# Three attention layers with feed-forward, linear and hyperbolic steps between

A Trainium2 kernel in raw Bass, and a series of changes to it. Each change is traced through the code, then its result is given.

The kernel runs three attention layers, "A", "B" and "C", with projection, feed-forward, linear and hyperbolic steps between them, in the order of `PROGRAM`. PE forms the products in PSUM banks, ACT takes exponentials and copies, DVE does maxima, norms and residuals, GPSIMD masks and splits operands, and SP issues the DMAs. For each layer, `plan` and `merge` build the step lists `first`, `stage` and `last`, and PE, DVE and SP each walk those lists. Score steps use a ring of 3 banks and 3 sets of `PT`, while max, mtr and otr steps share counted slots. All order between engines comes from semaphores such as `slot_free`, `pv_done`, `exp_done` and `a_free`.

## The inputs

The reference program's inputs, by name, type and shape:

~~~text
L0_attn_a_x: float32 [1, 2048, 256]
L0_attn_a_Wq: float32 [256, 256]
L0_attn_a_Wk: float32 [256, 256]
L0_attn_a_Wv: float32 [256, 256]
L0_attn_a_Wo: float32 [256, 256]
L0_attn_b_Wq: float32 [256, 256]
L0_attn_b_Wk: float32 [256, 256]
L0_attn_b_Wv: float32 [256, 256]
L0_attn_b_Wo: float32 [256, 256]
L0_ffn_w_gate: float32 [1024, 256]
L0_ffn_w_up: float32 [1024, 256]
L0_ffn_w_down: float32 [256, 1024]
L1_attn_a_W_attn: float32 [256, 768]
L1_attn_a_W_proj: float32 [256, 256]
L1_attn_a_lambda_q1: float32 [256]
L1_attn_a_lambda_k1: float32 [256]
L1_attn_a_lambda_q2: float32 [256]
L1_attn_a_lambda_k2: float32 [256]
L1_attn_b_Wkv: float32 [256, 64]
L1_attn_b_Wkup: float32 [64, 256]
L1_attn_b_Wvup: float32 [64, 256]
L1_attn_b_Wq: float32 [256, 256]
L1_attn_b_Wqr: float32 [256, 64]
L1_attn_b_Wkr: float32 [64, 64]
L1_attn_b_Wo: float32 [256, 256]
L1_ffn_weight: float32 [256, 256]
L1_ffn_scale: float32 [256]
~~~

## The kernel

This version passes the check below. Parts that the changes do not touch are left out, as marked.

~~~python
from contextlib import ExitStack
import numpy as np
import concourse.bass as bass
from concourse import mybir
F32 = mybir.dt.float32
BF16 = mybir.dt.bfloat16
I32 = mybir.dt.int32
ALU = mybir.AluOpType
ACT = mybir.ActivationFunctionType
AX = mybir.AxisListType
P = 128
T, D, HID = 2048, 256, 1024
H, DH = 16, 16
NB = T // P
CH = 512
NC = T // CH
BPC = CH // P
KD = D // P
HG = 4
NG = H // HG
W1 = 1024
PARTS = 3
SROWS = 6 * DH
MROW = SROWS
KROWS = SROWS + PARTS
ROPE = 64
LATENT = 64
LN_EPS = 1e-5
EPS = 1e-7
LOWEST = -3.0e38
LAMBDA_INIT = 0.2
DIFF_SCALE = (D // H // 2) ** -0.5
MAX_NORM = 0.99
LAG = 2
SETS = 3
RING2 = 3
class Count:
    def __init__(self, base=0):
        self.base, self.k = base, 0
    def next(self):
        self.k += 1
        return self.base + self.k
class Layer:
# ... lines 44 to 93 left out
    def diagonal(self, u):
        kind, c, sb, off = self.units[u]
        return self.causal and kind == "s" and sb >= BPC * c
    def plan(self):
        width = lambda u: (CH - self.units[u][3]) / CH
        ones, chunk_end = [], {}
        for n, (j, tb, i, s0, w, diag) in enumerate(self.jobs):
            for x in range(0, w, CH):
                ones.append((min(CH, w - x) / CH + (0.2 if x + CH >= w else 0), ("max", n, x // CH)))
            if n + 1 == len(self.jobs) or self.jobs[n + 1][1] // BPC > tb // BPC:
                c = tb // BPC
                ones += [(0.5, ("neg", c)), (2.0, ("mtr", c))]
                chunk_end[c] = sum(x[0] for x in ones)
        total = sum(x[0] for x in ones)
        twos = []
        for u in range(self.n_unit + LAG):
            if u < self.n_unit and self.units[u][0] != "m":
                r = 4 if self.rope else 1
                if u in self.added:
                    r = 0.2
                twos += [(r * width(u), ("score", u, j)) for j in range(HG)]
            if u >= LAG:
                k = u - LAG
                twos.append((4.3 * width(k) if self.units[k][0] == "s" else 6.0, ("pv", k)))
        whole = sum(x[0] for x in twos)
        start, run = {}, 0.0
        for cost, step in twos:
            if step[0] == "score" and step[1] in self.chunk_first and step[2] == 0:
                start[self.chunk_first.index(step[1])] = run / whole
            run += cost
# ... lines 124 to 128 left out
        slots = lambda k: sum(s[0] == "mtr" or (s[0] == "max" and s[2] == 0) for _, s in ones[:k])
        while slots(n_lead) % 2 or (ones[n_lead][1][0] == "max" and ones[n_lead][1][2] > 0) or ones[n_lead][1][0] == "mtr":
            n_lead += 1
        self.first = [s + (0,) for _, s in ones[:n_lead]]
        def merge(ahead):
            steps, late, run, given, at = [], [], 0.0, 0.0, 0
            for cost, step in twos:
                while at < len(ahead) and (given < (run + cost / 2) / whole * total or late):
                    if late and not (ahead[at][1][0] == "max" and ahead[at][1][2] > 0):
                        break
                    given += ahead[at][0]
                    steps.append(ahead[at][1])
                    at += 1
                if late and late[0][0] <= run:
                    steps.append(late.pop(0)[1])
                steps.append(step)
                run += cost
                if step[0] == "pv" and step[1] in self.chunk_last:
                    c = self.chunk_last.index(step[1])
                    steps.append(("save", c))
                    late.append((run + 6.0, ("otr", c)))
            steps += [s for _, s in ahead[at:]]
            return steps + [s for _, s in late]
        rest = [(x, s + (0,)) for x, s in ones[n_lead:]]
        self.stage = merge(rest + [(x, s + (1,)) for x, s in ones[:n_lead]])
        self.last = merge(rest)
KEPT = 8
AR_RING = 3
AR_OUT = 4
MARGIN = 0.04
CHAIN_NEG = 4
CHAIN_OUT = 1
def build(nc, a, out):
    nc.disable_value_cache = True
    ctx = ExitStack()
    with ctx:
        def sb(name, shape, dt=F32):
            return ctx.enter_context(nc.sbuf_tensor(name, shape, dt))
        def sem(name):
            return ctx.enter_context(nc.semaphore(name))
        X = sb("X", [P, NB, D])
        HT = sb("HT", [P, NC, KD, CH])
        ON = HT[:].rearrange("p c k t -> p (c k t)").rearrange("p (b d) -> p b d", d=D)
        VALL = sb("VALL", [P, NB, D])
        VG = sb("VG", [P, NB, HG, 2 * DH])
        QF = sb("QF", [P, 2 * HG * T // 2])
        KF = sb("KF", [P, 2 * HG * T // 2])
        QS = QF[:].bitcast(BF16)
        KS = KF[:].bitcast(BF16)
        PF = sb("PF", [P, SETS * HG * CH])
        PT = PF[:].rearrange("p (u j t) -> p u j t", u=SETS, j=HG)
        WA = sb("WA", [P, 6144])
        WB = sb("WB", [P, 4096])
        WC = sb("WC", [P, 3072])
        MASKS = sb("MASKS", [P, 2, W1], BF16)
        JUNK = sb("JUNK", [P, W1], BF16)
        OS = sb("OS", [P, CH])
        IDF = sb("IDF", [P, P])
        IDB = sb("IDB", [P, P], BF16)
        ONE = sb("ONE", [P, 1])
        ONESEL = sb("ONESEL", [P, P], BF16)
        MP = sb("MP", [P, 2, NC, HG, BPC])
        MX = sb("MX", [P, 2, HG, BPC])
        NM = sb("NM", [P, HG, PARTS, BPC], BF16)
        MR = sb("MR", [P, P], BF16)
        RZ = sb("RZ", [P, BPC, HG])
        ST = sb("ST", [P, BPC, 6])
        MV = sb("MV", [P, BPC, 2])
        NW = sb("NW", [P, 8, BPC])
        LAM = sb("LAM", [P, 8])
        QSC = sb("QSC", [P, 1])
        SEL = sb("SEL", [P, 2])
        PS = ctx.enter_context(nc.psum_tensor("PS", [P, 8 * CH], F32))
        bank = lambda b, n=CH, o=0: PS[:, b * CH + o:b * CH + o + n]
        GT = QF[:, 0:4096].rearrange("p (m t) -> p m t", t=CH)
        LNH = QF[:, 4096:6144].rearrange("p (x b d) -> p x b d", x=2, d=D)
        OT = QF[:, 6144:8192].rearrange("p (x k t) -> p x k t", x=2, k=KD)
        TH = PF[:, 0:1024].rearrange("p (x t) -> p x t", x=2)
        TA = PF[:, 1024:2048].rearrange("p (x t) -> p x t", x=2)
        Y2 = PF[:, 2048:3072].rearrange("p (b d) -> p b d", d=D)
        CUM = PF[:, 2048:4096].rearrange("p (x k t) -> p x k t", x=2, k=KD)
        CKV = PF[0:LATENT, 3072:4096].rearrange("p (x t) -> p x t", x=2)
        VH = PF[:, 4096:5120].rearrange("p (k t) -> p k t", k=KD)
        VS = PF[:, 5120:6144].rearrange("p (x t) -> p x t", x=2)
        STG = PF[:, 4096:5632].bitcast(BF16).rearrange("p (x i t) -> p x i t", x=2, i=PARTS)
        COS = KF[0:ROPE, 4096:4096 + T]
        SIN = KF[0:ROPE, 4096 + T:4096 + 2 * T]
        RA = WA[0:ROPE, 5120:6144].rearrange("p (x t) -> p x t", x=2)
        WGT = WA[:, 0:2048].rearrange("p (k m) -> p k m", k=KD)
        WUT = WA[:, 2048:4096].rearrange("p (k m) -> p k m", k=KD)
        WDT = WA[:, 4096:6144].rearrange("p (m d) -> p m d", d=D)
        sq = lambda w, o: w[:, o:o + KD * D].rearrange("p (k n) -> p k n", k=KD)
        W0 = {x: sq(WB, 512 * i) for i, x in enumerate(("q", "k", "v", "o"))}
        WL = {x: sq(WB, 2048 + 512 * i) for i, x in enumerate(("q", "k", "v", "o"))}
        WAT = WB[:, 0:1536].rearrange("p (k n) -> p k n", k=KD)
        W1A = {"q": sq(WB, 1536), "k": sq(WB, 2048), "v": WAT[:, :, 2 * D:3 * D], "o": sq(WB, 2560)}
        FG = WC[:, 0:2048].rearrange("p (b j d) -> p b j d", b=NB, j=HG)
        W2 = {"q": sq(WC, 0), "o": sq(WC, 512)}
        WN = sq(WC, 1024)
        SCALE = WC[:, 1536:1792]
        WKV = WC[:, 1792:1920].rearrange("p (k n) -> p k n", k=KD)
        WQR = [WC[:, 1920 + 128 * i:2048 + 128 * i].rearrange("p (k n) -> p k n", k=KD) for i in range(2)]
        WKR = [WC[0:LATENT, 2176 + 64 * i:2240 + 64 * i] for i in range(2)]
        WKUP = WC[0:LATENT, 2304:2560]
        WVUP = WC[0:LATENT, 2560:2816]
        RS = WA[:, 0:5120].bitcast(BF16).rearrange("p (i t) -> p i t", t=T)
        AR = [WA[:, 5120:6144], WC[:, 1792:2816], MASKS[:].rearrange("p i s -> p (i s)").bitcast(F32)]
        ARK = WB[:, 0:KEPT * CH].rearrange("p (n t) -> p n t", n=KEPT)
        ARS = PF[:, 0:AR_OUT * W1].rearrange("p (n s) -> p n s", n=AR_OUT)
        ROPE_Q, ROPE_K = (0, 1, 2), (3, 3, 4)
        NAT = {"gate": QF[:, 0:2048].rearrange("p (m d) -> p m d", d=D),
               "up": QF[:, 2048:4096].rearrange("p (m d) -> p m d", d=D),
               "down": QF[:, 6144:8192].rearrange("p (r m) -> p r m", r=KD)}
        NATL = {x: PF[:, 2048 + 512 * i:2048 + 512 * (i + 1)].rearrange("p (e d) -> p e d", e=KD) for i, x in enumerate(("q", "k", "v", "o"))}
        LV = WC[:, 2048:3072].rearrange("p (i d) -> p i d", d=D)
        L0 = Layer("a", True, True, False, sem)
        L1 = Layer("b", False, False, False, sem)
        L2 = Layer("c", True, False, True, sem)
        scr = {(L.name, w): nc.dram_tensor(f"parts_{L.name}_{w}", (PARTS, D, T), BF16, kind="Internal").ap()
               for L in (L0, L1, L2) for w in "qk"}
        scr_ar = nc.dram_tensor("rope_scores", (NB, P, T), F32, kind="Internal").ap()
        scr_r = {w: nc.dram_tensor(f"rope_parts_{w}", (PARTS, ROPE, T), BF16, kind="Internal").ap() for w in "qk"}
        x_in = sem("x_in")
        x_ins = [x_in] + [sem(f"x_in{c}") for c in range(1, NC)]
        w_nat_in = sem("w_nat_in")
        w0_in = sem("w0_in")
        w1_in = sem("w1_in")
# ... lines 256 to 270 left out
        lam_dots, lam_exp, lam_done = sem("lam_dots"), sem("lam_exp"), sem("lam_done")
        perm_done = sem("perm_done")
        l1w_free = sem("l1w_free")
        out_dma = sem("out_dma")
        vc = sem("vc")
        x_done = sem("x_done")
        ar_out = [sem(f"ar_out{i}") for i in range(AR_OUT)]
        ar_in = [sem(f"ar_in{i}") for i in range(AR_RING)]
        att = {"A": L0, "B": L1, "C": L2}
        def each(*kinds):
            return [(k, c) for k in kinds for c in range(NC)]
        def wave(*kinds):
            return [(kinds[i], c) for t in range(2 * len(kinds) + NC) for i in range(len(kinds)) for c in [t - 2 * i] if 0 <= c < NC]
        start = wave("in", "p0")
        start.insert(start.index(("p0", 0)) + 1, ("wt", 0))
        PROGRAM = [("in", start), ("A", None), ("", wave("o0", "ffn", "lin", "ffn") + each("p1")), ("B", None),
                   ("", wave("o1", "hyp", "p2") + each("ar")), ("C", None), ("", wave("o2", "hypout"))]
        HAS_NORM = {"in", "o0", "ffn", "lin", "o1", "hyp", "o2"}
        OUTW = {"o0": W0["o"], "o1": W1A["o"], "o2": W2["o"], "lin": WL["o"]}
        PROJ = {"p0": (L0, W0, T ** -0.5), "p1": (L1, W1A, None), "p2": (L2, W2, (DH + ROPE) ** -0.5)}
        N_TRANSPOSED = 16
        BANKS = {"in": (0, 0), "wt": (0, N_TRANSPOSED), "p0": (4, 2), "p1": (4, 2), "p2": (8, 3), "o0": (2, 2), "o1": (2, 2), "o2": (2, 2),
                 "ffn": (18, 0), "lin": (6, 2), "hyp": (2, 0), "hypout": (2, 0)}
        ar_banks = lambda c: (BPC * (c + 1), sum(L2.units[u][1] == c for u in L2.added))
        D_COUNT, A_COUNT, HT_AT = {}, {}, []
        d_total, a_total = 0, 0
        for kind, steps in PROGRAM:
            if steps is None:
                D_COUNT[kind], A_COUNT[kind] = d_total, a_total
                continue
            pending = False
            for i, (k, c) in enumerate(steps):
# ... lines 303 to 306 left out
                if k == "wt":
                    wt_done = a_total
                if pending:
                    a_total += KD
                    HT_AT.append(a_total)
                pending = k in HAS_NORM
        L_KEY = {"a": "A", "b": "B", "c": "C"}
        block = ctx.enter_context(nc.Block())
        STACK_DMAS = 16 * 12
        ROW_DMAS = 16 * HG
        PARTS_ORDER = [("q", 0), ("q", 1), ("k", 0), ("k", 1)]
        N_CONST = 8
        passed = {n: sem(f"passed_{n}") for n in ("sp", "pool", "dve")}
        def settled(name, engine):
            engine.sem_inc(passed[name], 1)
        @block.sync
        def _(sp):
# ... lines 324 to 334 left out
            for i, x in enumerate(("lq1", "lk1", "lq2", "lk2")):
                sp.dma_start(LV[:, i, :], a[x].partition_broadcast(P)).then_inc(lam_in, 16)
            sp.dma_start(SEL[:], a["rows"]).then_inc(lam_in, 16)
            parts = Count()
            parts_at = {}
            def parts_to_dram(dst, rows):
                n = parts.next() - 1
                sp.wait_ge(parts_ready, n + 1)
                sp.dma_start(dst, STG[0:rows, n % 2, :, :]).then_inc(parts_out[n % 2], 16)
            def project(kind, c):
                L = PROJ[kind][0]
                t = slice(c * CH, (c + 1) * CH)
                for w, e in PARTS_ORDER:
                    parts_to_dram(scr[L.name, w][:, e * P:(e + 1) * P, t].rearrange("i f t -> f i t"), P)
                if L.rope:
                    for w in "qk":
                        parts_to_dram(scr_r[w][:, :, t].rearrange("i f t -> f i t"), ROPE)
                parts_at[L.name, c] = parts.k
                if (kind, c) == ("p0", 1):
                    sp.wait_ge(a_free, wt_done)
                if c > 0:
                    load_chunk(L, c - 1)
            def load_stacks(L, group, parity, t=slice(0, T)):
                def rows(w, i):
                    x = scr[L.name, w][i, bass.ds(group * (HG * DH), HG * DH), t]
                    return x.rearrange("(j d) t -> d j t", d=DH)
                for dst, w, order in ((QS, "q", (0, 0, 0, 1, 1, 2)), (KS, "k", (0, 1, 2, 0, 1, 0))):
                    for n, i in enumerate(order):
                        x = dst[n * DH:(n + 1) * DH, bass.ds(parity * (HG * T), HG * T)]
                        sp.dma_start(x.rearrange("d (j t) -> d j t", j=HG)[:, :, t], rows(w, i)).then_inc(L.stack_in, 16)
            def load_chunk(L, c):
                for i in range(2):
                    sp.wait_ge(parts_out[i], 16 * ((parts_at[L.name, c] + 1 - i) // 2))
                if c > 0:
                    sp.wait_ge(L.stack_in, c * STACK_DMAS)
                load_stacks(L, 0, 0, slice(c * CH, (c + 1) * CH))
            def max_rows(L, parity, c, ring):
                sp.wait_ge(L.slot_free, ring)
                settled("sp", sp)
                n = PARTS * BPC
                for j in range(HG):
                    dst = QS[MROW:KROWS, bass.ds(parity * (HG * T) + (j * T + c * CH), CH)]
                    sp.dma_start(dst.rearrange("i (n t) -> i n t", t=P), MR[j * n:(j + 1) * n, :]).then_inc(L.max_rows_in, 16)
            def ar_load(L, n):
                tb, i, s0, w = L.tiles[n]
                sp.dma_start(AR[n % AR_RING][:, 0:w], scr_ar[tb, :, s0:s0 + w]).then_inc(ar_in[n % AR_RING], 16)
            def rows_of(L, steps, group, base, more=True):
                ring = 0
                for step in steps:
                    if step[0] in ("mtr", "otr") or (step[0] == "max" and step[2] == 0):
                        ring += 1
                    if step[0] == "mtr":
                        max_rows(L, (group + step[2]) & 1, step[1], base + ring)
                    if L.rope and step[0] == "max" and L.jobs[step[1]][0] == HG - 1 and (step[2] + 1) * CH >= L.jobs[step[1]][4]:
                        n = step[1] // HG + AR_RING
                        if more or n < len(L.tiles):
                            sp.wait_ge(L.slot_free, base + ring)
                            settled("sp", sp)
                            ar_load(L, n % len(L.tiles))
            def rope_tiles(L, c, d0):
                if c == 0:
                    load_chunk(L, NC - 1)
                    rq, rk = scr_r["q"], scr_r["k"]
                    for i, (top, bottom) in enumerate(((rq[0], rq[0]), (rq[1], rq[1]), (rq[0], rq[2]), (rk[0], rk[1]), (rk[2], rk[0]))):
                        sp.dma_start(RS[0:ROPE, i, :], top).then_inc(L.rope_in, 16)
                        sp.dma_start(RS[ROPE:P, i, :], bottom).then_inc(L.rope_in, 16)
                for n, (tb, i, s0, w) in enumerate(L.tiles):
                    if tb // BPC == c:
                        d0 += (w + CH - 1) // CH
                        sp.wait_ge(d_free, d0)
                        sp.dma_start(scr_ar[tb, :, s0:s0 + w], ARS[:, n % AR_OUT, 0:w]).then_inc(ar_out[n % AR_OUT], 16)
            def attention(L):
                if not L.rope:
                    load_chunk(L, NC - 1)
                sp.wait_ge(L.stack_in, NC * STACK_DMAS)
                load_stacks(L, 1, 1)
                if L.rope:
                    for i in range(AR_OUT):
                        sp.wait_ge(ar_out[i], 16 * len(L.tiles[i::AR_OUT]))
                    for n in range(AR_RING):
                        ar_load(L, n)
                rows_of(L, L.first, 0, 0)
                with sp.Fori(0, NG - 2) as g:
                    rows_of(L, L.stage, g, g * L.r_stage + L.r_first)
                    sp.wait_ge(L.pv_done, (g + 1) * L.n_unit)
                    sp.wait_ge(L.stack_in, (g + (NC + 1)) * STACK_DMAS)
                    settled("sp", sp)
                    load_stacks(L, g + 2, g & 1)
                g = NG - 2
                rows_of(L, L.stage, g, g * L.r_stage + L.r_first)
                rows_of(L, L.last, g + 1, (g + 1) * L.r_stage + L.r_first, more=False)
            for kind, steps in PROGRAM:
                if steps is None:
                    attention(att[kind])
                    if kind == "A":
                        sp.wait_ge(L0.pv_done, NG * L0.n_unit)
                        for dst, src in ((W2["q"], km(a["L1b_q"])), (W2["o"], km(a["L1b_o"])), (WN, km(a["hyp_w"])),
                                         (SCALE, a["hyp_scale"].partition_broadcast(P)),
# ... lines 433 to 443 left out
                for k, c, d0, a0 in steps:
# ... lines 445 to 448 left out
                    if (k, c) == ("p2", 0):
                        sp.wait_ge(L1.pv_done, NG * L1.n_unit)
                        sp.dma_start(COS, a["cos"]).then_inc(rope_tab_in, 16)
                        sp.dma_start(SIN, a["sin"]).then_inc(rope_tab_in, 16)
                    if k in PROJ:
                        project(k, c)
                    if k == "ar":
                        rope_tiles(L2, c, d0)
                    if k == "hypout":
                        sp.wait_ge(x_done, c + 1)
                        ov = out.rearrange("o (b p) d -> p (o b) d", p=P)
                        sp.dma_start(ov[:, BPC * c:BPC * (c + 1), :], X[:, BPC * c:BPC * (c + 1), :]).then_inc(out_dma, 16)
            sp.wait_ge(out_dma, 16 * NC)
        @block.gpsimd
        def _(pool):
            g_ = nc.gpsimd
            order = Count()
            def link(ins):
                ins.then_inc(gp, 1)
                pool.wait_ge(gp, order.next())
            consts = Count()
            def constant(ins):
                ins.then_inc(const_ready, 1)
                pool.wait_ge(const_ready, consts.next())
            link(g_.memset(IDF[:], 0.0))
            link(g_.affine_select(out=IDF[:], in_=IDF[:], compare_op=ALU.not_equal, fill=1.0, base=0,
# ... lines 475 to 483 left out
            constant(g_.memset(VG[:, :, :, DH:2 * DH], 1.0))
            constant(g_.memset(FG[:, NB - 1, :, :], 0.0))
            constant(g_.memset(KS[MROW:KROWS, :], 1.0))
            parts = Count()
            def split(rows):
                n = parts.next() - 1
                pool.wait_ge(middle_ready, n + 1)
                g_.tensor_tensor(STG[0:rows, n % 2, 2, :], TA[0:rows, n % 2, :], STG[0:rows, n % 2, 1, :], ALU.subtract)\
                    .then_inc(parts_ready, 1)
            def stage(L, g):
                chain = Count(g * (NB - 1))
                quarter = NB // 4
                for i in range(4):
                    b = slice(quarter * i, quarter * (i + 1))
                    src = VALL[:, b, bass.ds(g * (HG * DH), HG * DH)].rearrange("p b (j d) -> p b j d", d=DH)
                    g_.tensor_copy(VG[:, b, :, 0:DH], src).then_inc(L.v_ready, 1)
                for step in L.stage:
                    if step[0] != "score":
                        continue
                    _, u, j = step
                    kind, c, sb_, off = L.units[u]
                    if L.diagonal(u):
                        tile = PT[:, u % SETS, j, off:off + P]
                        pool.wait_ge(L.exp_done, g * L.n_exp + (L.exp_no[u] + j + 1))
                        settled("pool", pool)
                        g_.affine_select(out=tile, in_=tile, compare_op=ALU.is_ge, fill=0.0, base=0,
                                         pattern=[[1, P]], channel_multiplier=-1).then_inc(L.mask_done, 1)
                    if kind == "e":
                        if c == 0 and j == 0:
                            pool.wait_ge(L.v_ready, g * 4 + 4)
                            for b in range(NB - 2, -1, -1):
                                g_.tensor_tensor(FG[:, b], FG[:, b + 1], VG[:, b + 1], ALU.add).then_inc(L.suffix_ready, 1)
                                pool.wait_ge(L.suffix_ready, chain.next())
                        m = u + 1
                        if m >= SETS and j == 0:
                            pool.wait_ge(L.pv_done, g * L.n_unit + (m - SETS + 1))
                        pool.wait_ge(L.exp_done, g * L.n_exp + (L.exp_no[u] + j + 1))
                        settled("pool", pool)
                        v = lambda s: PT[:, s, j, :].rearrange("p (b t) -> p b t", t=P)
                        g_.affine_select(out=v(m % SETS), in_=v(u % SETS), compare_op=ALU.is_ge, fill=0.0, base=-1,
                                         pattern=[[0, BPC], [-1, P]], channel_multiplier=1).then_inc(L.mask_done, 1)
                pool.wait_ge(L.pv_done, (g + 1) * L.n_unit)
            for kind, steps in PROGRAM:
                if steps is None:
                    L = att[kind]
                    pool.wait_ge(a_free, A_COUNT[kind])
                    with pool.Fori(0, NG) as g:
                        stage(L, g)
                    continue
                for k, c, d0, a0 in steps:
                    if (k, c) == ("p1", 0):
                        pool.wait_ge(w1_in, 32)
                        half = D // 2
                        for n, w in enumerate(("q", "k")):
# ... lines 538 to 550 left out
        def _(pe):
            mm = nc.tensor.matmul
            nd, na = Count(), Count()
            def d_bank():
                n = nd.next() - 1
                if n >= 4:
                    pe.wait_ge(d_free, n - 3)
                return n % 4
            def a_bank():
                n = na.next() - 1
                if n >= 4:
                    pe.wait_ge(a_free, n - 3)
                return 4 + n % 4
            def over_k(dst, left, right, n=KD):
                for k in range(n):
                    ins = mm(dst, left(k), right(k), start=k == 0, stop=k == n - 1)
                return ins
            def rope_product(dst, left, l0, m, right, r0, n, start=True):
                for r in range(3):
                    ins = mm(dst, RS[:, left[r], l0:l0 + m], RS[:, right[r], r0:r0 + n], start=start and r == 0, stop=r == 2)
                return ins
# ... lines 572 to 590 left out
            def norm_transposes(n):
                pe.wait_ge(norm_ready, n + 1)
                for k in range(KD):
                    b = a_bank()
                    for i in range(BPC):
                        ins = nc.tensor.transpose(bank(b, P, i * P), LNH[:, n % 2, i, k * P:(k + 1) * P], IDF[:])
                    ins.then_inc(a_ready, 1)
            def token_major(left, right, n_k, ring, ready, wide=2):
                for h in range(BPC // 2):
                    b = ring()
                    for i in range(2):
                        ins = over_k(bank(b, D, i * D), lambda k: left(k, 2 * h + i), right, n_k)
                    ins.then_inc(ready, 1)
            def main(k, c, d0, a0):
# ... lines 605 to 611 left out
                if k in ("p0", "p1"):
                    L, W, _ = PROJ[k]
# ... lines 614 to 621 left out
                if k == "p2":
                    L, W, _ = PROJ[k]
# ... lines 624 to 682 left out
            def max_piece(L, n, x, slot, off):
                j, tb, i, s0, w, diag = L.jobs[n]
                s0, width = s0 + x * CH, min(CH, w - x * CH)
                ins = mm(bank(slot + x, width), QS[0:SROWS, off + j * T + tb * P:off + j * T + (tb + 1) * P],
                         KS[0:SROWS, off + j * T + s0:off + j * T + s0 + width], start=True, stop=True)
                if (x + 1) * CH >= w:
                    ins.then_inc(L.slot_ready, 1)
            def attention_steps(L, steps, group, base):
                ring = Count(base)
                for step in steps:
# ... lines 693 to 734 left out
                    if step[0] == "pv":
# ... lines 736 to 751 left out
                        for i, (t0, t1) in enumerate(pieces):
                            for j in range(HG):
                                V = VG[:, sb_, j, :] if kind == "s" else (FG if kind == "e" else VG)[:, BPC * c + i, j, :]
# ... lines 755 to 757 left out
            def attention(L):
                pe.wait_ge(d_free, D_COUNT[L_KEY[L.name]])
                pe.wait_ge(a_free, A_COUNT[L_KEY[L.name]])
                pe.wait_ge(const_ready, N_CONST)
                attention_steps(L, L.first, 0, 0)
                for g in range(NG - 1):
                    attention_steps(L, L.stage, g, g * L.r_stage + L.r_first)
                g = NG - 1
                attention_steps(L, L.last, g, g * L.r_stage + L.r_first)
                pe.wait_ge(L.slot_free, NG * L.r_stage)
                pe.wait_ge(L.out_saved, NG * NC)
# ... lines 769 to 789 left out
        def _(act):
# ... lines 791 to 793 left out
            def take(dst, src_of, scale=1.0, rows=P):
                n = na.next() - 1
                act.wait_ge(a_ready, n + 1)
                src = src_of(4 + n % 4)
                if scale == 1.0:
                    return sc.copy(dst, src)
                return sc.mul(dst, src, scale)
            def weight_copies():
                for w in (WGT, WUT):
                    for k in range(KD):
                        for m in range(2):
                            take(w[:, k, m * CH:(m + 1) * CH], bank).then_inc(a_free, 1)
                for m in range(4):
                    take(WDT[:, 2 * m:2 * m + 2, :], lambda b: bank(b).rearrange("p (m d) -> p m d", d=D)).then_inc(a_free, 1)
                for w in ("q", "k", "v", "o"):
                    take(WL[w], lambda b: bank(b).rearrange("p (k e) -> p k e", k=KD)).then_inc(a_free, 1)
            def main(k, c, d0, a0):
                if k == "wt":
                    weight_copies()
                if k == "lin":
                    for e in range(KD):
                        n = c_v.next()
                        if n > 2:
                            act.wait_ge(v_used, n - 2)
                        take(VS[:, n % 2, :], bank).then_inc(a_free, 1)
                if k in ("o0", "o1", "o2"):
                    for kk in range(KD):
                        take(OT[:, c % 2, kk, :], bank, 1.0 - LAMBDA_INIT if k == "o1" else 1.0).then_inc(a_free, 1)
                if k == "p2":
                    take(CKV[:, c % 2, :], lambda b: bank(b)[0:LATENT]).then_inc(a_free, 1)
                if k in ("p0", "p1", "p2"):
                    for _ in PARTS_ORDER:
# ... lines 826 to 829 left out
                    for h in range(2):
                        b0 = BPC * c + 2 * h
                        take(VALL[:, b0:b0 + 2, :], lambda b: bank(b).rearrange("p (b d) -> p b d", d=D)).then_inc(a_free, 1)
                if k == "ffn":
                    for m in range(HID // P):
                        n = c_tanh.next()
                        act.wait_ge(d_ready, d0 + 2 * m + 1)
                        if n > 2:
                            act.wait_ge(d_free, gates[n - 3])
                        gates.append(d0 + 2 * m + 1)
                        sc.activation(TH[:, n % 2, :], bank((d0 + 2 * m) % 4), ACT.Tanh, scale=0.5).then_inc(tanh_ready, 1)
                if k == "ar":
                    for u, n in L2.added.items():
                        if L2.units[u][1] == c:
                            take(ARK[:, n, :], bank).then_inc(a_free, 1)
                if k in ("hyp", "hypout"):
                    act.wait_ge(n2_ready, c_n2.next())
                    sc.activation(NW[:, 5, :], NW[:, 4, :], ACT.Tanh).then_inc(n2_tanh, 1)
            parts = Count()
            def middle_part(rows):
                n = parts.next() - 1
                act.wait_ge(split_ready, n + 1)
                sc.copy(STG[0:rows, n % 2, 1, :], TA[0:rows, n % 2, :]).then_inc(middle_ready, 1)
            def norm_copies(c):
                for k in range(KD):
                    take(HT[:, c, k, :], bank).then_inc(a_free, 1)
            gates = []
            for kind, steps in PROGRAM:
                if steps is None:
                    L = att[kind]
                    if kind == "A":
                        act.wait_ge(lam_dots, 1)
                        sc.activation(LAM[:, 2:4], LAM[:, 4:6], ACT.Exp).then_inc(lam_exp, 1)
                    if L.rope:
                        for i in range(AR_OUT):
                            act.wait_ge(ar_out[i], 16 * len(L.tiles[i::AR_OUT]))
                    with act.Fori(0, NG) as g:
                        for u in L.exps:
                            for j in range(HG):
                                n = L.exp_no[u] + j
                                off = L.units[u][3]
                                if u in L.added:
                                    act.wait_ge(L.rope_added, g * (HG * len(L.added)) + (HG * L.added[u] + j + 1))
                                else:
                                    act.wait_ge(L.score_ready, g * L.n_exp + (n + 1))
                                if j == 0 and u >= SETS:
                                    act.wait_ge(L.pv_done, g * L.n_unit + (u - SETS + 1))
                                if j == 0 and u >= SETS and L.units[u - SETS][0] == "e":
                                    act.wait_ge(L.mask_done, g * L.n_mask + (L.mask_no[u - SETS + 1] + HG))
                                sc.activation(PT[:, u % SETS, j, off:CH], bank(4 + n % RING2, CH - off), ACT.Exp).then_inc(L.exp_done, 1)
                    continue
# ... lines 881 to 887 left out
        def _(dve):
# ... lines 889 to 892 left out
            def link(*ins):
                for i in ins:
                    i.then_inc(vc, 1)
                    order.k += 1
                dve.wait_ge(vc, order.k)
            def bank_in():
                n = nd.next() - 1
                dve.wait_ge(d_ready, n + 1)
                return n % 4
            def rsqrt(dst, src, tmp):
                link(v.tensor_scalar(dst.bitcast(I32), src.bitcast(I32), 1, None, ALU.logical_shift_right))
                link(v.tensor_scalar(dst.bitcast(I32), dst.bitcast(I32), -1.0, float(0x5F3759DF), ALU.mult, ALU.add))
                for _ in range(4):
                    link(v.scalar_tensor_tensor(out=tmp, in0=dst, scalar=-0.5, in1=src, op0=ALU.mult, op1=ALU.mult))
                    link(v.tensor_tensor(tmp, tmp, dst, ALU.mult))
                    link(v.scalar_tensor_tensor(out=dst, in0=tmp, scalar=1.5, in1=dst, op0=ALU.add, op1=ALU.mult))
# ... lines 909 to 921 left out
            def residual(c):
                for h in range(2):
                    b = bank_in()
                    x = X[:, BPC * c + 2 * h:BPC * c + 2 * h + 2, :]
                    ins = v.tensor_tensor(x, bank(b).rearrange("p (b d) -> p b d", d=D), x, ALU.add)
                    ins.then_inc(d_free, 1)
                    order_x(ins)
            def order_x(ins):
                dve.wait_ge(d_free, nd.k)
            def parts(rows, n):
                if n >= 2:
                    dve.wait_ge(parts_out[n % 2], 16 * (n // 2))
                link(v.tensor_copy(STG[0:rows, n % 2, 0, :], TH[0:rows, n % 2, :]))
                v.tensor_tensor(TA[0:rows, n % 2, :], TH[0:rows, n % 2, :], STG[0:rows, n % 2, 0, :], ALU.subtract)\
                    .then_inc(split_ready, 1)
            def main(k, c, d0, a0):
                if k in PROJ:
# ... lines 939 to 962 left out
                                v.scalar_tensor_tensor(out=RA[:, i, :], in0=bank(b)[0:ROPE], scalar=s, in1=tab[:, t],
                                                       op0=ALU.mult, op1=ALU.mult).then_inc(d_free, 1)
                            dve.wait_ge(d_free, nd.k)
                            link(v.tensor_tensor(TH[0:ROPE, n % 2, :], RA[:, 0, :], RA[:, 1, :], ALU.add))
                            parts(ROPE, n)
                if k in ("o0", "o1", "o2"):
                    residual(c)
                if k == "ffn":
                    for m in range(HID // P):
                        n = c_tanh.next()
                        bg = bank_in()
                        dve.wait_ge(tanh_ready, n)
                        v.scalar_tensor_tensor(out=TA[:, n % 2, :], in0=TH[:, n % 2, :], scalar=1.0, in1=bank(bg),
                                               op0=ALU.add, op1=ALU.mult).then_inc(d_free, 1)
                        dve.wait_ge(d_free, nd.k)
                        bu = bank_in()
# ... lines 979 to 981 left out
                if k == "lin":
                    for e in range(KD):
                        b = bank_in()
                        n = KD * c + e + 1
                        dve.wait_ge(a_free, a0 + e + 1)
                        v.tensor_tensor(TA[:, n % 2, :], bank(b), VS[:, n % 2, :], ALU.mult).then_inc(d_free, 1)
                        dve.wait_ge(d_free, nd.k)
                        init = 0.0 if c == 0 else CUM[:, (c + 1) % 2, e, CH - 1:CH]
# ... lines 990 to 1047 left out
            def attention_steps(L, steps, group, base, chain_base):
                ring, chain = Count(base), Count(chain_base)
                def clink(ins):
                    ins.then_inc(L.chain, 1)
                    dve.wait_ge(L.chain, chain.next())
                for step in steps:
# ... lines 1054 to 1058 left out
                    if step[0] == "max" and (step[2] + 1) * CH >= L.jobs[step[1]][4]:
# ... lines 1060 to 1063 left out
                        if L.rope:
# ... lines 1065 to 1067 left out
                            if j == 0:
                                dve.wait_ge(ar_in[a % AR_RING], 16 * ((group + step[3]) * (len(L.tiles) // AR_RING) + a // AR_RING + 1))
                            ins = v.tensor_tensor_reduce(out=JUNK[:, 0:w], in0=src, in1=AR[a % AR_RING][:, 0:w], scale=1.0,
                                                         scalar=LOWEST, op0=ALU.add, op1=ALU.max, accum_out=dst)
# ... lines 1072 to 1080 left out
                        ins.then_inc(L.slot_free, 1)
                    if step[0] == "score" and step[1] in L.added:
                        _, u, j = step
                        e = L.exp_no[u] + j
                        dve.wait_ge(L.score_ready, group * L.n_exp + e + 1)
                        b = bank(4 + e % RING2)
                        v.tensor_tensor(b, b, ARK[:, L.added[u], :], ALU.add).then_inc(L.rope_added, 1)
                    if step[0] == "neg":
                        c = step[1]
                        dve.wait_ge(L.slot_free, base + ring.k)
                        clink(v.tensor_tensor(MX[:, 0], MP[:, 0, c], MP[:, 1, c], ALU.max))
                        clink(v.tensor_scalar(NM[:, :, 0], MX[:, 0], -1.0, None, ALU.mult))
                        clink(v.scalar_tensor_tensor(out=MX[:, 1], in0=MX[:, 0], scalar=-1.0, in1=NM[:, :, 0],
# ... lines 1094 to 1096 left out
                    if step[0] == "mtr":
# ... lines 1098 to 1100 left out
                        rows = PARTS * HG * BPC
                        v.tensor_copy(MR[0:rows, :], bank(slot).bitcast(BF16)[0:rows, 0:P]).then_inc(L.slot_free, 1)
                    if step[0] == "save":
                        dve.wait_ge(L.pv_done, group * L.n_unit + (L.chunk_last[step[1]] + 1))
# ... lines 1105 to 1113 left out
            def lambdas():
# ... lines 1115 to 1122 left out
                v.scalar_tensor_tensor(out=QSC[:], in0=SEL[:, 1:2], scalar=LAM[:, 6:7], in1=LAM[:, 7:8], op0=ALU.mult,
                                       op1=ALU.add).then_inc(lam_done, 1)
            def attention(L):
                link(v.memset(MP[:], LOWEST))
                if L.rope:
                    dve.wait_ge(a_free, A_COUNT[L_KEY[L.name]])
                attention_steps(L, L.first, 0, 0, 0)
                for g in range(NG - 1):
                    attention_steps(L, L.stage, g, g * L.r_stage + L.r_first, g * L.chain_stage + L.chain_first)
                g = NG - 1
                attention_steps(L, L.last, g, g * L.r_stage + L.r_first, g * L.chain_stage + L.chain_first)
# ... lines 1134 to 1148 left out
_NAMES = {"x": "L0_attn_a_x", "L0a_q": "L0_attn_a_Wq", "L0a_k": "L0_attn_a_Wk", "L0a_v": "L0_attn_a_Wv", "L0a_o": "L0_attn_a_Wo",
# ... lines 1150 to 1155 left out
def _shape_constants():
    inv = (1.0 / np.power(np.float32(10000.0), np.arange(0, ROPE, 2, dtype=np.float32) / np.float32(ROPE))).astype(np.float32)
    angle = np.outer(inv, np.arange(T, dtype=np.float32)).astype(np.float32)
    cos, sin = np.cos(angle).astype(np.float32), np.sin(angle).astype(np.float32)
    first = (np.arange(P) % DH < DH // 2).astype(np.float32)
    return {"cos": np.concatenate([cos, cos]), "sin": np.concatenate([-sin, sin]), "rows": np.stack([first, 1 - first], 1)}
def kernel(**inputs):
    import concourse.bacc as bacc
    from concourse.bass_utils import run_bass_kernel_spmd
    nc = bacc.Bacc("TRN2", target_bir_lowering=False, num_devices=1)
    given = {k: np.ascontiguousarray(inputs[n]) for k, n in _NAMES.items()}
    given.update(_shape_constants())
    arrays = {f"in_{k}": np.ascontiguousarray(x) for k, x in given.items()}
    aps = {k: nc.dram_tensor(f"in_{k}", x.shape, mybir.dt.from_np(x.dtype), kind="ExternalInput").ap() for k, x in given.items()}
    out = nc.dram_tensor("out_0", (1, T, D), F32, kind="ExternalOutput").ap()
    build(nc, aps, out)
    return run_bass_kernel_spmd(nc, [arrays], core_ids=[0]).results[0]["out_0"]
~~~

## The check

Each version is built for the chip and then run in the instruction-level simulator with its race detector on. The run must end, and the outputs must be finite and agree with the reference within bounds. A version can fail by a data race (a PSUM bank conflict among them), a semaphore race, a deadlock, NaN or inf, wrong values, a read of memory that it has not written, or a refusal by the build. The simulator fills memory that was never written with NaN and refuses most reads of bytes that still belong to an earlier tile.

## Change 1, to the kernel above

This one passes the check and is taken as given; some later changes start from it.

~~~diff
--- before.py
+++ after.py
@@ -114,7 +114,8 @@
                 twos += [(r * width(u), ("score", u, j)) for j in range(HG)]
             if u >= LAG:
                 k = u - LAG
-                twos.append((4.3 * width(k) if self.units[k][0] == "s" else 6.0, ("pv", k)))
+                at = len(twos) - 2 if twos[-1][1][:2] == ("score", u) else len(twos)
+                twos.insert(at, (4.3 * width(k) if self.units[k][0] == "s" else 6.0, ("pv", k)))
         whole = sum(x[0] for x in twos)
         start, run = {}, 0.0
         for cost, step in twos:
@@ -152,7 +153,7 @@
         rest = [(x, s + (0,)) for x, s in ones[n_lead:]]
         self.stage = merge(rest + [(x, s + (1,)) for x, s in ones[:n_lead]])
         self.last = merge(rest)
-KEPT = 8
+KEPT = 16
 AR_RING = 3
 AR_OUT = 4
 MARGIN = 0.04
@@ -233,7 +234,8 @@
         WVUP = WC[0:LATENT, 2560:2816]
         RS = WA[:, 0:5120].bitcast(BF16).rearrange("p (i t) -> p i t", t=T)
         AR = [WA[:, 5120:6144], WC[:, 1792:2816], MASKS[:].rearrange("p i s -> p (i s)").bitcast(F32)]
-        ARK = WB[:, 0:KEPT * CH].rearrange("p (n t) -> p n t", n=KEPT)
+        XT = X[:].rearrange("p b d -> p (b d)")
+        ARK = [w[:, n * CH:(n + 1) * CH] for w in (WB, XT) for n in range(KEPT // 2)]
         ARS = PF[:, 0:AR_OUT * W1].rearrange("p (n s) -> p n s", n=AR_OUT)
         ROPE_Q, ROPE_K = (0, 1, 2), (3, 3, 4)
         NAT = {"gate": QF[:, 0:2048].rearrange("p (m d) -> p m d", d=D),
@@ -246,6 +248,7 @@
         L2 = Layer("c", True, False, True, sem)
         scr = {(L.name, w): nc.dram_tensor(f"parts_{L.name}_{w}", (PARTS, D, T), BF16, kind="Internal").ap()
                for L in (L0, L1, L2) for w in "qk"}
+        scr_x = nc.dram_tensor("residual", (P, NB, D), F32, kind="Internal").ap()
         scr_ar = nc.dram_tensor("rope_scores", (NB, P, T), F32, kind="Internal").ap()
         scr_r = {w: nc.dram_tensor(f"rope_parts_{w}", (PARTS, ROPE, T), BF16, kind="Internal").ap() for w in "qk"}
         x_in = sem("x_in")
@@ -274,6 +277,7 @@
         out_dma = sem("out_dma")
         vc = sem("vc")
         x_done = sem("x_done")
+        x_out, x_back = sem("x_out"), sem("x_back")
         ar_out = [sem(f"ar_out{i}") for i in range(AR_OUT)]
         ar_in = [sem(f"ar_in{i}") for i in range(AR_RING)]
         att = {"A": L0, "B": L1, "C": L2}
@@ -293,6 +297,7 @@
                  "ffn": (18, 0), "lin": (6, 2), "hyp": (2, 0), "hypout": (2, 0)}
         ar_banks = lambda c: (BPC * (c + 1), sum(L2.units[u][1] == c for u in L2.added))
         D_COUNT, A_COUNT, HT_AT = {}, {}, []
+        NORM_OF = {}
         d_total, a_total = 0, 0
         for kind, steps in PROGRAM:
             if steps is None:
@@ -310,6 +315,8 @@
                     a_total += KD
                     HT_AT.append(a_total)
                 pending = k in HAS_NORM
+                if pending:
+                    NORM_OF[k, c] = len(HT_AT)
         L_KEY = {"a": "A", "b": "B", "c": "C"}
         block = ctx.enter_context(nc.Block())
         STACK_DMAS = 16 * 12
@@ -423,6 +430,11 @@
                 g = NG - 2
                 rows_of(L, L.stage, g, g * L.r_stage + L.r_first)
                 rows_of(L, L.last, g + 1, (g + 1) * L.r_stage + L.r_first, more=False)
+                if L.rope:
+                    sp.wait_ge(L.rope_added, NG * HG * KEPT)
+                    for c in range(NC):
+                        b = slice(BPC * c, BPC * (c + 1))
+                        sp.dma_start(X[:, b, :], scr_x[:, b, :]).then_inc(x_back, 16)
             for kind, steps in PROGRAM:
                 if steps is None:
                     attention(att[kind])
@@ -452,6 +464,10 @@
                         sp.dma_start(SIN, a["sin"]).then_inc(rope_tab_in, 16)
                     if k in PROJ:
                         project(k, c)
+                    if k == "p2":
+                        sp.wait_ge(norm_ready, NORM_OF["hyp", c] + 1)
+                        b = slice(BPC * c, BPC * (c + 1))
+                        sp.dma_start(scr_x[:, b, :], X[:, b, :]).then_inc(x_out, 16)
                     if k == "ar":
                         rope_tiles(L2, c, d0)
                     if k == "hypout":
@@ -839,9 +855,11 @@
                         gates.append(d0 + 2 * m + 1)
                         sc.activation(TH[:, n % 2, :], bank((d0 + 2 * m) % 4), ACT.Tanh, scale=0.5).then_inc(tanh_ready, 1)
                 if k == "ar":
+                    if c == 0:
+                        act.wait_ge(x_out, 16 * NC)
                     for u, n in L2.added.items():
                         if L2.units[u][1] == c:
-                            take(ARK[:, n, :], bank).then_inc(a_free, 1)
+                            take(ARK[n], bank).then_inc(a_free, 1)
                 if k in ("hyp", "hypout"):
                     act.wait_ge(n2_ready, c_n2.next())
                     sc.activation(NW[:, 5, :], NW[:, 4, :], ACT.Tanh).then_inc(n2_tanh, 1)
@@ -966,6 +984,8 @@
                             link(v.tensor_tensor(TH[0:ROPE, n % 2, :], RA[:, 0, :], RA[:, 1, :], ALU.add))
                             parts(ROPE, n)
                 if k in ("o0", "o1", "o2"):
+                    if (k, c) == ("o2", 0):
+                        dve.wait_ge(x_back, 16 * NC)
                     residual(c)
                 if k == "ffn":
                     for m in range(HID // P):
@@ -1084,7 +1104,7 @@
                         e = L.exp_no[u] + j
                         dve.wait_ge(L.score_ready, group * L.n_exp + e + 1)
                         b = bank(4 + e % RING2)
-                        v.tensor_tensor(b, b, ARK[:, L.added[u], :], ALU.add).then_inc(L.rope_added, 1)
+                        v.tensor_tensor(b, b, ARK[L.added[u]], ALU.add).then_inc(L.rope_added, 1)
                     if step[0] == "neg":
                         c = step[1]
                         dve.wait_ge(L.slot_free, base + ring.k)
~~~

## Change 2, to the kernel above

~~~diff
--- before.py
+++ after.py
@@ -212,8 +212,8 @@
         VS = PF[:, 5120:6144].rearrange("p (x t) -> p x t", x=2)
         STG = PF[:, 4096:5632].bitcast(BF16).rearrange("p (x i t) -> p x i t", x=2, i=PARTS)
         COS = KF[0:ROPE, 4096:4096 + T]
-        SIN = KF[0:ROPE, 4096 + T:4096 + 2 * T]
-        RA = WA[0:ROPE, 5120:6144].rearrange("p (x t) -> p x t", x=2)
+        SIN = KF[0:ROPE, 4096 + T:8192]
+        RA = VG[0:ROPE].rearrange("p b j d -> p (b j d)")[:, 0:1024].rearrange("p (x t) -> p x t", x=2)
         WGT = WA[:, 0:2048].rearrange("p (k m) -> p k m", k=KD)
         WUT = WA[:, 2048:4096].rearrange("p (k m) -> p k m", k=KD)
         WDT = WA[:, 4096:6144].rearrange("p (m d) -> p m d", d=D)
~~~

The change moves the scratch RA from WA to the first 1024 columns of VG on 64 partitions, and writes the end of SIN as 8192. Two things are to be checked: whether VG[:, :, :, DH:2 * DH] holds ones when the pv matmuls of L2 read it, and whether all reads of VG by L1 are finished before DVE writes RA in p2.

A partition of `VG` is 16 blocks of 4 heads of 32 columns, 2048 in all. Columns 16 to 31 of each head get ones from `constant(g_.memset(VG[:, :, :, DH:2 * DH], 1.0))`, which stands ahead of GPSIMD's loop over `PROGRAM`. The new `RA` is columns 0 to 1023 on partitions 0 to 63: blocks 0 to 7, ones included. In p2 DVE writes `out=RA[:, i, :]`, two halves of 512 columns. In the third attention, `stage` refreshes only `VG[:, b, :, 0:DH]`. So 512 of those 1024 columns still hold rotary products when pv takes `VG[:, sb_, j, :]` with `sb_` below 8, and the columns meant as plain sums of exponentials come out weighted by them.

At the second place, the `bank(b)` that DVE multiplies into `RA` is a p2 product, queued on PE behind the pv matmuls of L1. The Trainium skill's "TensorE: Matmul & The Clock Gate" states that matmuls complete in program order, so L1's reads are over. The lost ones alone make the outputs wrong.

Verdict: it gives wrong values.

Result: the version gave wrong values.

~~~text
output 0 (1, 2048, 256): relative error 5.154e+02 (under 2e-2 is asked for); farthest at (0, 995, 75): -260218.953125 for 2.277039051055908
~~~

## Change 3, on top of change 1

~~~diff
--- before.py
+++ after.py
@@ -110,7 +110,7 @@
             if u < self.n_unit and self.units[u][0] != "m":
                 r = 4 if self.rope else 1
                 if u in self.added:
-                    r = 0.2
+                    r = 1
                 twos += [(r * width(u), ("score", u, j)) for j in range(HG)]
             if u >= LAG:
                 k = u - LAG
@@ -133,26 +133,38 @@
         self.first = [s + (0,) for _, s in ones[:n_lead]]
         def merge(ahead):
             steps, late, run, given, at = [], [], 0.0, 0.0, 0
+            work = sum(x for x, _ in ahead) + HG * len(self.added) + NC * (SAVE_WORK + OTR_WORK)
             for cost, step in twos:
-                while at < len(ahead) and (given < (run + cost / 2) / whole * total or late):
+                while at < len(ahead) and (given < (run + cost / 2) / whole * work or late):
                     if late and not (ahead[at][1][0] == "max" and ahead[at][1][2] > 0):
                         break
                     given += ahead[at][0]
                     steps.append(ahead[at][1])
                     at += 1
+                if step[0] == "score" and step[1] in self.chunk_first and step[2] == 0:
+                    need = ("mtr", self.chunk_first.index(step[1]), 0)
+                    while need in [s for _, s in ahead[at:]]:
+                        given += ahead[at][0]
+                        steps.append(ahead[at][1])
+                        at += 1
                 if late and late[0][0] <= run:
                     steps.append(late.pop(0)[1])
+                    given += OTR_WORK
                 steps.append(step)
+                if step[0] == "score" and step[1] in self.added:
+                    given += 1
                 run += cost
                 if step[0] == "pv" and step[1] in self.chunk_last:
                     c = self.chunk_last.index(step[1])
                     steps.append(("save", c))
+                    given += SAVE_WORK
                     late.append((run + 6.0, ("otr", c)))
             steps += [s for _, s in ahead[at:]]
             return steps + [s for _, s in late]
         rest = [(x, s + (0,)) for x, s in ones[n_lead:]]
         self.stage = merge(rest + [(x, s + (1,)) for x, s in ones[:n_lead]])
         self.last = merge(rest)
+SAVE_WORK, OTR_WORK = 1.0, 0.8
 KEPT = 16
 AR_RING = 3
 AR_OUT = 4
~~~

The change makes merge count added scores, save and otr as work, and draws pending steps up to a chunk's mtr before that chunk's first score. Two things are to be checked: whether the need loop, run while late holds an otr, keeps max pieces contiguous and slots in step across engines, and whether every ("mtr", c, 0) precedes its scores without a wait on a later step.

While `late` holds an otr, the first loop passes only entries ("max", n, x) with x above 0 and breaks at any other, so `at` rests on a job boundary. The need loop then copies `ahead` in order and ends just after an mtr, where the next entry is a piece 0 or nothing. Only after that can `late.pop(0)` append the otr, so none falls between two pieces of a job. Every entry is still appended once. PE, DVE and SP walk the same list, and `rows_of` adds one for each mtr, otr and piece 0, so the slot counts agree.

If ("mtr", c, 0) is no longer in `ahead[at:]`, an earlier step already did that work. Otherwise all max and neg entries of chunk c and the mtr go in before `steps.append(step)`. DVE's neg waits for `base + ring.k`, a count of steps already walked. DVE's copy into `MR` raises `slot_free`, SP waits for that ring count and sends four row DMAs. Nothing in this chain stands behind the score, so PE can wait for the rows.

Verdict: it passes the check.

Result: the version passed the check.

## Change 4, on top of change 1

~~~diff
--- before.py
+++ after.py
@@ -424,17 +424,12 @@
                 with sp.Fori(0, NG - 2) as g:
                     rows_of(L, L.stage, g, g * L.r_stage + L.r_first)
                     sp.wait_ge(L.pv_done, (g + 1) * L.n_unit)
-                    sp.wait_ge(L.stack_in, (g + (NC + 1)) * STACK_DMAS)
+                    sp.wait_ge(L.stack_in, (g + 2) * STACK_DMAS)
                     settled("sp", sp)
                     load_stacks(L, g + 2, g & 1)
                 g = NG - 2
                 rows_of(L, L.stage, g, g * L.r_stage + L.r_first)
                 rows_of(L, L.last, g + 1, (g + 1) * L.r_stage + L.r_first, more=False)
-                if L.rope:
-                    sp.wait_ge(L.rope_added, NG * HG * KEPT)
-                    for c in range(NC):
-                        b = slice(BPC * c, BPC * (c + 1))
-                        sp.dma_start(X[:, b, :], scr_x[:, b, :]).then_inc(x_back, 16)
             for kind, steps in PROGRAM:
                 if steps is None:
                     attention(att[kind])
@@ -464,10 +459,6 @@
                         sp.dma_start(SIN, a["sin"]).then_inc(rope_tab_in, 16)
                     if k in PROJ:
                         project(k, c)
-                    if k == "p2":
-                        sp.wait_ge(norm_ready, NORM_OF["hyp", c] + 1)
-                        b = slice(BPC * c, BPC * (c + 1))
-                        sp.dma_start(scr_x[:, b, :], X[:, b, :]).then_inc(x_out, 16)
                     if k == "ar":
                         rope_tiles(L2, c, d0)
                     if k == "hypout":
@@ -503,7 +494,8 @@
             parts = Count()
             def split(rows):
                 n = parts.next() - 1
-                pool.wait_ge(middle_ready, n + 1)
+                pool.wait_ge(split_ready, n + 1)
+                link(g_.tensor_copy(STG[0:rows, n % 2, 1, :], TA[0:rows, n % 2, :]))
                 g_.tensor_tensor(STG[0:rows, n % 2, 2, :], TA[0:rows, n % 2, :], STG[0:rows, n % 2, 1, :], ALU.subtract)\
                     .then_inc(parts_ready, 1)
             def stage(L, g):
~~~

The change removes the DMAs between X and scr_x, lowers the stack_in threshold in the attention loop, and has split on GPSIMD copy the middle part after split_ready. Two things are to be checked: whether x_out and x_back reach the 16 * NC for which ACT and DVE wait, and whether the writes to STG[0:rows, n % 2, 1, :] by split and middle_part are ordered.

In the version it starts from, four SP copies at 16 each bring `x_out` to 64, and four more bring `x_back` to 64. The diff deletes both copy lines, while ACT keeps `act.wait_ge(x_out, 16 * NC)` at ("ar", 0) and DVE keeps its `x_back` wait at ("o2", 0). ACT would park there for good. That fault lies after attention "B"; the p0 projections in the first entry of `PROGRAM` run long before it.

For each part n, DVE raises `split_ready` once `TA` is written. ACT's `middle_part` waits for `split_ready` at n + 1 and copies `TA` into `STG[0:rows, n % 2, 1, :]`; the old `split` waited on the `middle_ready` this raises, so it runs for every part. The new `split` waits for the same n + 1 and has GPSIMD copy the same source to the same place.

At n = 0 a single increment to 1 releases both engines. The `middle_ready` wait is deleted, and `link` waits only on GPSIMD's own `gp`. Two engines write 512 bf16 values per partition with nothing between them: a data race on `PF`.

Verdict: it fails with a data race.

Result: the version failed with a data race.

~~~text
RaceCondition: Single-core race (core 0)
WRITE(PF) without proper synchronization with prior op WRITE(PF) which is Activation instruction #5, but this WRITE is only synchronized with Activation instructions through #2.
Prior Instruction I-19508 : ACT TensorCopy wait:S[split_ready]>=1 out=[dt.bfloat16@PF_set+8704:[[12288, 128], [1, 512]]] in=[dt.float32@PF_set+1024:[[6144, 128], [1, 512]]]  update:S[middle_ready]++1
Current Instruction I-2375 :  PL TensorCopy wait:S[split_ready]>=1 out=[dt.bfloat16@PF_set+8704:[[12288, 128], [1, 512]]] in=[dt.float32@PF_set+1024:[[6144, 128], [1, 512]]]  update:S[gp]++1
~~~
